# Two-layer graph network with neighbour sums formed by one-hot matmuls

A Trainium2 kernel in raw Bass, and a series of changes to it. Each change is traced through the code, then its result is given.

The kernel sums messages over edges twice: layer 0 adds gathered node rows to edge features, applies a ReLU and scatters the result with one-hot matmuls, and layer 1 works on node features held as three bfloat16 parts. With the inputs checked here `D` is 32, `D3` 96, `C` 98 and `G` 125, so the kernel has `NC` 77 and `NG` 75. Layer 1 is one software pipeline over steps `k`: the sync and GpSimd queues load and gather rows, the vector engine builds one-hot operands and adds PSUM results into `acc`, the tensor engine forms the count matmuls into `built`, the products into `applied` and the sums into `agg`, `slot_ps` and `put`, and the scalar engine copies `built` and `applied` out of PSUM. `built` is a ring of PSUM buffers, while `agg`, `slot_ps` and `put` share the one bank `shared`. Every hand-over between engines inside this pipeline is an explicit semaphore count such as `l_chunk`, `l_built`, `l_counts`, `l_sum`, `l_added` and `l_moved`.

## The inputs

The reference program's inputs, by name, type and shape:

~~~text
x: float32 [12500, 32]
src: int32 [400000]
dst: int32 [400000]
edge_attr_32: float32 [400000, 32]
L0_gnn_eps: float32 [1]
~~~

## The kernel

This version passes the check below. Parts that the changes do not touch are left out, as marked.

~~~python
import concourse.bass as bass
from concourse import mybir
from contextlib import ExitStack
F32, BF16, F16, I32, U32 = mybir.dt.float32, mybir.dt.bfloat16, mybir.dt.float16, mybir.dt.int32, mybir.dt.uint32
ALU = mybir.AluOpType
ACT = mybir.ActivationFunctionType
AX = mybir.AxisListType
P = 128
PARTS = 3
SPAN = 7
LN_EPS = 1e-5
ROUND = 12582912.0
def build(nc, x, src, dst, edge, eps, out, table, x1):
    N, D = x.shape
    E = src.shape[0]
    J = 25
    GE = P * J
    G = E // GE
    W = P
    C = -(-N // P)
    DE = D + 1
    D3 = PARTS * D
    TAIL = N - (P - 1) * C
    JG = 16
    NG = 3 * J
    NC = G - NG * JG // J
    CE0 = NG * JG * P
    KEYS = C * SPAN
    HK = KEYS // 2
    CH = 5
    HT = [13, J - 13]
    HS = [n * SPAN for n in HT]
    assert G * GE == E and G % 2 == 1 and NC <= P and C % 2 == 0 and CE0 + NC * GE == E and CE0 % GE == 0
    assert 0 < TAIL <= C and HK <= 512 and max(HS) <= P and J % CH == 0 and J - 1 <= C
    with ExitStack() as ctx:
        def allocators(stack):
            return (lambda name, shape, dt=F32: stack.enter_context(nc.sbuf_tensor(name, shape, dt)),
                    lambda name: stack.enter_context(nc.psum_tensor(name, [P, 512], F32)))
        sb, pb = allocators(ctx)
        def sem(name):
            return ctx.enter_context(nc.semaphore(name))
        iota_i = sb("iota_i", [P, P], I32)
        iota = sb("iota", [P, P])
        iota_b = sb("iota_b", [P, P], BF16)
        col_i = sb("col_i", [P, 1], I32)
        col = sb("col", [P, 1])
        high = sb("high", [P, 2])
        low = sb("low", [P, 2])
        ident = sb("ident", [P, P])
        fold = sb("fold", [D3, D])
        ones = sb("ones", [P, 1])
        zero_bf = sb("zero_bf", [P, P], BF16)
        eps_t = sb("eps_t", [P, 1])
        ln_eps = sb("ln_eps", [P, 1])
        acc = sb("acc", [D3, P * C + W])
        r_out = sb("r_out", [P, C])
        r_in = sb("r_in", [P, C])
        x_parts = sb("x_parts", [P, C, D3], BF16)
        hi_all = sb("hi_all", [P, J, NC])
        key_all = sb("key_all", [P, J, NC])
        first_i = sb("first_i", [J, NC], I32)
        first_g = sb("first_g", [1, NG], I32)
        place = sb("place", [max(HS), 2, NC])
        counted = sb("counted", [DE, G])
        count = sb("count", [DE, 1])
        lost = sb("lost", [DE, 1], I32)
        lost1 = sb("lost1", [1, 1], I32)
        s_const = sem("s_const")
# ... lines 69 to 79 left out
            def __init__(self, s):
                self.s, self.n = s, 0
            def __call__(self, ins):
                ins.then_inc(self.s, 1)
                self.n += 1
                return self.n
        V, A, PE = Tally(s_v), Tally(s_a), Tally(s_pe)
        def last_dim(ap, n):
            return ap.unsqueeze(2).to_broadcast([ap.shape[0], ap.shape[1], n])
        def tiles_of(ap, n):
            return ap.unsqueeze(1).to_broadcast([P, n, P])
        def load_indices(sp, g, n, src_d, dst_d, base_d, s):
            e0, ne = g * (n * P), n * P
            sp.dma_start(src_d, src[bass.ds(e0, ne)].rearrange("(p j) -> p j", p=P)).then_inc(s, 16)
            sp.dma_start(dst_d, dst[bass.ds(e0, ne)].rearrange("(p j) -> p j", p=P)).then_inc(s, 16)
            if base_d is not None:
                sp.dma_start(base_d, dst[bass.ds(e0, 1)].unsqueeze(0).to_broadcast([P, 1])).then_inc(s, 16)
        def load_edges(sp, g, edge_d, s):
            e0 = g * GE
            sp.dma_start(edge_d.rearrange("p j d -> p (j d)"),
                         edge[bass.ds(e0, GE), :].rearrange("(p j) d -> p (j d)", p=P)).then_inc(s, 16)
        def gathers(gp, n, nodes, rows_d, src_d, s):
            for j in range(n):
                gp.indirect_dma_start(
                    rows_d[:, j, :], None, nodes,
                    bass.IndirectOffsetOnAxis(ap=src_d[:, j:j + 1].bitcast(U32), axis=0),
                ).then_inc(s, 16)
        first_layer = ctx.enter_context(ExitStack())
        x_0 = first_layer.enter_context(nc.sbuf_tensor("x_0", [P, C, D], F32))
        with nc.Block() as block:
            @block.gpsimd
            def _(gp):
                gp.iota(iota_i[:, :], [[1, P]], base=0, channel_multiplier=0).then_inc(s_const, 1)
                gp.iota(col_i[:, :], [[0, 1]], base=0, channel_multiplier=1).then_inc(s_const, 1)
            @block.vector
            def _(ve):
                V(ve.memset(zero_bf[:, :], 0.0))
                V(ve.memset(ones[:, :], 1.0))
                V(ve.memset(ln_eps[:, :], LN_EPS))
                ve.wait_ge(s_const, 2)
                V(ve.tensor_copy(iota[:, :], iota_i[:, :]))
                V(ve.tensor_copy(iota_b[:, :], iota_i[:, :]))
                V(ve.tensor_copy(col[:, :], col_i[:, :]))
                for q, m in enumerate((D, SPAN)):
                    n = V(ve.tensor_scalar(high[:, q:q + 1], col_i[:, :], 0.5 - m / 2, 1.0 / m, ALU.add, ALU.mult))
                ve.wait_ge(s_v, n)
                n = V(ve.tensor_scalar(high[:, :], high[:, :], ROUND, ROUND, ALU.add, ALU.subtract))
                V(ve.tensor_scalar(ident[:, :], iota[:, :], col[:, 0:1], None, ALU.is_equal))
                ve.wait_ge(s_v, n)
                for q, m in enumerate((D, SPAN)):
                    n = V(ve.scalar_tensor_tensor(low[:, q:q + 1], high[:, q:q + 1], -float(m), col[:, :], ALU.mult, ALU.add))
                ve.wait_ge(s_v, n)
                V(ve.tensor_scalar(fold[:, :], iota[0:D3, 0:D], low[0:D3, 0:1], None, ALU.is_equal))
        n_const = V.n
        def layer_0():
            turns = G // 2
            def both(engine, step):
                with engine.Fori(0, turns) as i:
                    for slot in range(2):
                        step(i, slot, i * 2 + slot)
                step(turns, 0, G - 1)
            with ExitStack() as own:
                sb, pb = allocators(own)
                src_t = sb("src_t", [P, 2, J], I32)
                dst_t = sb("dst_t", [P, 2, J], I32)
                base_t = sb("base_t", [P, 2, 1], I32)
                edge_t = sb("edge_t", [P, 2, J, D])
                rows = sb("rows", [P, 2, J, D])
# ... lines 148 to 169 left out
                VG = 10
                TB = 512 // NC
                ROUNDS = [(what, t, min(TB, J - t)) for what in range(2) for t in range(0, J, TB)]
                def prepare_dve(ve):
                    def after(ins):
                        ve.wait_ge(s_v, V(ins))
# ... lines 176 to 214 left out
                with nc.Block() as block:
                    @block.vector
                    def _(ve):
                        nonlocal n_keys, n_bad, v0
                        n_keys, _, n_bad = prepare_dve(ve)
                        v0 = V.n
                        def step(i, slot, g):
                            v = g * VG + v0
                            ve.wait_ge(s_in[slot], (i + 1) * 64)
                            ve.tensor_scalar(rel[:, :], dst_t[:, slot, :], base_t[:, slot, 0:1], None, ALU.subtract).then_inc(s_v, 1)
                            base = ve.value_load(dst_t[0:1, slot, 0:1], min_val=0, max_val=N - 1)
                            ve.tensor_scalar(quot[:, :], src_t[:, slot, :], 0.5 - C / 2, 1.0 / C, ALU.add, ALU.mult).then_inc(s_v, 1)
                            ve.wait_ge(s_v, v + 2)
                            ve.tensor_scalar(s_hi[:, :], quot[:, :], ROUND, ROUND, ALU.add, ALU.subtract).then_inc(s_v, 1)
                            ve.wait_ge(s_v, v + 3)
                            ve.scalar_tensor_tensor(s_lo[:, :], s_hi[:, :], -float(C), src_t[:, slot, :], ALU.mult, ALU.add).then_inc(s_v, 1)
                            ve.tensor_tensor(hi_hot[:, :, :], tiles_of(iota[:, :], J), last_dim(s_hi[:, :], P), ALU.is_equal).then_inc(s_v, 1)
                            ve.wait_ge(s_v, v + 4)
                            ve.tensor_tensor(lo_hot[:, :, :], tiles_of(iota[:, :], J)[:, :, 0:C], last_dim(s_lo[:, :], C), ALU.is_equal).then_inc(s_v, 1)
                            ve.tensor_tensor(dst_hot[:, :, :], tiles_of(iota[:, :], J), last_dim(rel[:, :], W), ALU.is_equal).then_inc(s_v, 1)
                            ve.wait_ge(s_rows[slot], (i + 1) * (16 * J))
                            ve.tensor_tensor(edge_t[:, slot, :, :], edge_t[:, slot, :, :], rows[:, slot, :, :], ALU.add).then_inc(s_v, 1)
                            ve.wait_ge(s_agg, g + 1)
                            window = acc[0:DE, bass.ds(base, W)]
                            ve.tensor_tensor(window, window, agg[:, :], ALU.add).then_inc(s_v, 1)
                            ve.tensor_reduce(counted[D:DE, bass.ds(g, 1)], agg[D:DE, :], AX.X, ALU.add).then_inc(s_v, 1)
                        both(ve, step)
                    @block.sync
                    def _(sp):
                        def load(g, slot):
                            load_indices(sp, g, J, src_t[:, slot, :], dst_t[:, slot, :], base_t[:, slot, :], s_in[slot])
                            load_edges(sp, g, edge_t[:, slot, :, :], s_in[slot])
                        for slot in range(2):
                            load(slot, slot)
                        sp.dma_start(c_dst[:, :, :].rearrange("g j p -> g (j p)"), dst[CE0:E].rearrange("(g e) -> g e", e=GE)).then_inc(s_prep, 16)
                        sp.dma_start(c_src[:, :, :].rearrange("g j p -> g (j p)"), src[CE0:E].rearrange("(g e) -> g e", e=GE)).then_inc(s_prep, 16)
                        with nc.allow_non_contiguous_dma(reason="one index of each tile, once"):
                            sp.dma_start(first_i[:, :], dst[CE0:E].rearrange("(g j p) -> j g p", p=P, j=J)[:, :, 0]).then_inc(s_prep, 16)
                            sp.dma_start(first_g[:, :], dst[0:CE0].rearrange("(a g e) -> a g e", a=1, e=JG * P)[:, :, 0]).then_inc(s_prep, 16)
                        sp.dma_start(eps_t[:, :], eps.unsqueeze(0).to_broadcast([P, 1])).then_inc(s_x, 16)
                        sp.wait_ge(s_v, n_const + 1)
                        sp.dma_start(x_0[0:P - 1, :, :], x[0:(P - 1) * C, :].rearrange("(p c) d -> p c d", c=C)).then_inc(s_x, 16)
                        sp.dma_start(x_0[P - 1:P, 0:TAIL, :], x[(P - 1) * C:N, :].unsqueeze(0)).then_inc(s_x, 16)
                        def refill(i, slot, g):
                            sp.wait_ge(s_a, g + (len(ROUNDS) + 1))
                            load(g + 2, slot)
                        with sp.Fori(0, turns - 1) as i:
                            for slot in range(2):
                                refill(i, slot, i * 2 + slot)
                        refill(turns - 1, 0, G - 3)
                    @block.gpsimd
                    def _(gp):
                        for h in range(2):
                            gp.iota(pick_i[:, h, :], [[1, max(HT)], [0, SPAN]], base=h * HT[0], channel_multiplier=0).then_inc(s_const, 1)
                        def step(i, slot, g):
                            gp.wait_ge(s_in[slot], (i + 1) * 64)
                            gp.sem_inc(s_mark, 1)
                            gathers(gp, J, x[:, :], rows[:, slot, :, :], src_t[:, slot, :], s_rows[slot])
                        both(gp, step)
                    @block.scalar
                    def _(sc):
                        for k, (what, t, m) in enumerate(ROUNDS):
                            sc.wait_ge(s_pe, k + 1)
                            A(sc.activation((hi_all, key_all)[what][:, t:t + m, :],
                                            turn[k % 2][:, 0:m * NC].rearrange("p (t g) -> p t g", g=NC), ACT.Copy))
                        def step(i, slot, g):
                            sc.wait_ge(s_v, g * VG + (v0 + 8))
                            sc.activation(msg[:, :, 0:D], edge_t[:, slot, :, :], ACT.Relu).then_inc(s_a, 1)
                        both(sc, step)
                    @block.tensor
                    def _(te):
                        te.wait_ge(s_v, n_const)
                        te.matmul(hist[:, :], zero_bf[:, :], zero_bf[:, 0:C], start=True, stop=False)
                        prepare_pe(te)
                        def step(i, slot, g):
                            te.wait_ge(s_v, g * VG + (v0 + 6))
                            for j in range(J):
                                te.matmul(hist[:, :], hi_hot[:, j, :], lo_hot[:, j, :], start=False, stop=False)
                            te.wait_ge(s_a, g + (len(ROUNDS) + 1))
                            for j in range(J):
                                last = te.matmul(agg[:, :], msg[:, j, :], dst_hot[:, j, :], start=(j == 0), stop=(j == J - 1))
                            last.then_inc(s_agg, 1)
                        both(te, step)
                        PE(te.matmul(hist[:, :], zero_bf[:, :], zero_bf[:, 0:C], start=False, stop=True))
                V.n += VG * G
                A.n += G
                with nc.Block() as block:
                    @block.vector
                    def _(ve):
                        ve.wait_ge(s_v, V.n)
                        n = V(ve.tensor_reduce(count[D:DE, :], counted[D:DE, :], AX.X, ALU.add))
                        ve.wait_ge(s_v, n)
                        V(ve.tensor_scalar(lost[D:DE, :], count[D:DE, :], float(E), None, ALU.not_equal))
                general_sums(0, x[:, :], J, DE, (src_t, dst_t, rows, rel, dst_hot, agg), edge_t, msg)
        n_keys = n_bad = v0 = 0
        def layer_1():
            LAST = max(NC + 1, NG)
            pairs = min(NC, NG) // 2 - 1
            def each(engine, step, last):
                step(0, 0, 0)
                step(1, 1, 0)
                with engine.Fori(0, pairs) as i:
                    for slot in range(2):
                        step(i * 2 + (2 + slot), slot, i + 1)
                for k in range(2 + 2 * pairs, last + 1):
                    step(k, k % 2, k // 2)
            def within(k, lo, hi):
                return not isinstance(k, int) or lo <= k <= hi
            with ExitStack() as own:
                sb, pb = allocators(own)
                src_t = sb("src_1", [P, 2, JG], I32)
                dst_t = sb("dst_1", [P, 2, JG], I32)
                base_t = sb("base_1", [P, 2, 1], I32)
                rows = sb("rows_1", [P, 2, JG, D3], BF16)
                rel = sb("rel_1", [P, JG])
                dst_hot = sb("dst_hot_1", [P, JG, W], BF16)
                reach = sb("reach", [P, 2, NG])
                ends = sb("ends", [P, 2])
                outside = sb("outside", [P, 1])
                hi_g = sb("hi_g", [P, 2, J])
                key_g = sb("key_g", [P, 2, J])
                hi_hot = sb("hi_hot_1", [P, 2, CH, P], BF16)
                key_hot = sb("key_hot", [P, 2, CH, KEYS], BF16)
                counts = sb("counts", [P, 2, C, J * SPAN], BF16)
                prod = sb("prod", [D3, J * SPAN])
                slots = sb("slots", [max(HS), 2, D])
                place_hot = sb("place_hot", [max(HS), 2, W])
                built = [own.enter_context(nc.psum_tensor(f"built{k}", [P, 2, 512], F32)) for k in range(3)]
                applied = pb("applied")[0:D3, 0:J * SPAN]
                shared = pb("shared")
                agg = shared[0:D3, 0:W]
                small = shared[:, W:512]
                slot_ps = small[0:max(HS), 0:2 * D]
                put = small[0:D, 2 * D:2 * D + W]
                key_iota = sb("key_iota", [P, KEYS], F16)[:, :]
                l_in = [sem(f"l_in{k}") for k in range(2)]
                l_rows = [sem(f"l_rows{k}") for k in range(2)]
                l_hot = sem("l_hot")
                l_rel = sem("l_rel")
                l_keys = sem("l_keys")
                l_chunk = sem("l_chunk")
                l_place = sem("l_place")
                l_added = sem("l_added")
                l_moved = sem("l_moved")
                l_sum = sem("l_sum")
                l_built = sem("l_built")
                l_applied = sem("l_applied")
                l_slot = sem("l_slot")
                l_put = sem("l_put")
                l_counts = sem("l_counts")
                l_reach = sem("l_reach")
                l_prod = sem("l_prod")
                l_iota = sem("l_iota")
                iota_k = dst_hot[:, :, :].rearrange("p j w -> p (j w)")[:, 0:2 * KEYS].bitcast(I32)
                RING = [t % 3 for t in range(J - 1)] + [1]
                def since(t):
                    return next(d for d in range(1, J) if RING[(t - d) % J] == RING[t])
                def counts_of(slot, t):
                    return (counts[:, slot, :, t * SPAN:(t + 1) * SPAN].rearrange("p (h c) d -> p h c d", h=2),
                            built[RING[t]][:, :, 0:HK].rearrange("p h (c d) -> p h c d", d=SPAN))
                with nc.Block() as block:
                    @block.sync
                    def _(sp):
                        def step(g, slot, use):
                            if within(g, 2, NG):
                                sp.wait_ge(l_rows[slot], use * (16 * JG))
                                sp.wait_ge(l_hot, g - 1)
                            load_indices(sp, g, JG, src_t[:, slot, :], dst_t[:, slot, :], base_t[:, slot, :], l_in[slot])
                        each(sp, step, NG - 1)
                    @block.gpsimd
                    def _(gp):
                        gp.iota(iota_k, [[1, KEYS]], base=0, channel_multiplier=0).then_inc(l_iota, 1)
                        def step(g, slot, use):
                            gp.wait_ge(l_in[slot], (use + 1) * 48)
                            gp.sem_inc(s_mark, 1)
                            if within(g, 2, NG):
                                gp.wait_ge(l_sum, g - 1)
                                gp.sem_inc(s_mark, 1)
                            gathers(gp, JG, table[:, :], rows[:, slot, :, :], src_t[:, slot, :], l_rows[slot])
                        each(gp, step, NG - 1)
                    @block.vector
                    def _(ve):
                        ve.wait_ge(l_iota, 1)
                        ve.tensor_copy(key_iota, iota_k).then_inc(l_iota, 1)
                        ve.wait_ge(l_iota, 2)
                        ve.sem_inc(l_moved, 1)
                        def step(k, slot, use):
# ... lines 402 to 405 left out
                            HJ = JG // 2
                            def dst_hots(j0, j1):
                                return ve.tensor_tensor(dst_hot[:, j0:j1, :], tiles_of(iota_b[:, :], j1 - j0),
                                                        last_dim(rel[:, j0:j1], W), ALU.is_equal)
                            def chunk(q):
                                if not building:
                                    return
                                r = (slot + q) % 2
                                if not (isinstance(k, int) and k * J + q * CH < 2 * CH):
                                    ve.wait_ge(l_built, k * J + (q * CH - CH))
                                ve.tensor_tensor(hi_hot[:, r, :, :], tiles_of(iota_b[:, :], CH), last_dim(hi_g[:, slot, q * CH:(q + 1) * CH], P), ALU.is_equal)
                                for t in range(CH):
                                    last = ve.tensor_scalar(key_hot[:, r, t, :], key_iota, key_g[:, slot, q * CH + t:q * CH + t + 1], None, ALU.is_equal)
                                last.then_inc(l_chunk, 1)
                            if building:
                                ve.tensor_copy(hi_g[:, slot, :], hi_all[:, :, bass.ds(k, 1)].squeeze(2)).then_inc(l_keys, 1)
                                ve.tensor_copy(key_g[:, slot, :], key_all[:, :, bass.ds(k, 1)].squeeze(2)).then_inc(l_keys, 1)
                                ve.wait_ge(l_keys, k * 2 + 2)
                            chunk(0)
                            if hot:
                                if within(k, 1, NG - 1):
                                    ve.wait_ge(l_hot, k)
                                ve.wait_ge(l_in[slot], (use + 1) * 48)
                                ve.tensor_scalar(rel[:, :], dst_t[:, slot, :], base_t[:, slot, 0:1], None, ALU.subtract).then_inc(l_rel, 1)
                            if adding:
                                base = ve.value_load(first_g[0:1, bass.ds(k - 1, 1)], min_val=0, max_val=N - 1)
                                ve.wait_ge(l_sum, k)
                                if within(k, 2, NG):
                                    ve.wait_ge(l_moved, k - 1)
                                window = acc[:, bass.ds(base, W)]
                                ve.tensor_tensor(window, window, agg[:, :], ALU.add).then_inc(l_added, 1)
                            if hot:
                                ve.wait_ge(l_rel, k + 1)
                                ve.tensor_reduce(reach[:, 0:1, bass.ds(k, 1)].squeeze(2), rel[:, :], AX.X, ALU.max).then_inc(l_reach, 1)
                                ve.tensor_reduce(reach[:, 1:2, bass.ds(k, 1)].squeeze(2), rel[:, :], AX.X, ALU.min).then_inc(l_reach, 1)
                            chunk(1)
                            if hot:
                                dst_hots(0, HJ)
                            chunk(2)
                            if placing:
                                for h in range(2):
                                    ve.tensor_scalar(place_hot[0:HS[h], h, :], iota[0:HS[h], :], place[0:HS[h], h, bass.ds(k - 2, 1)], None, ALU.is_equal)
                                ve.wait_ge(l_slot, k - 1)
                                for h in range(2):
                                    last = ve.tensor_copy(slots[0:HS[h], h, :], slot_ps[0:HS[h], h * D:(h + 1) * D])
                                last.then_inc(l_place, 1)
                            chunk(3)
                            if hot:
                                dst_hots(HJ, JG).then_inc(l_hot, 1)
                            chunk(4)
                            if placing:
                                first = ve.value_load(first_i[0:1, bass.ds(k - 2, 1)], min_val=0, max_val=N - 1)
                                ve.wait_ge(l_put, k - 1)
                                ve.wait_ge(l_added, k if within(k, 2, NG) else NG)
                                window = acc[0:D, bass.ds(first, W)]
                                ve.tensor_tensor(window, window, put, ALU.add).then_inc(l_moved, 1)
                        each(ve, step, LAST)
                    @block.scalar
                    def _(sc):
                        def step(k, slot, use):
                            if within(k, 0, NC - 1):
                                for t in range(J):
                                    if t == 0 and within(k, 2, NC - 1):
                                        sc.wait_ge(l_applied, k - 1)
                                    sc.wait_ge(l_built, k * J + (t + 1))
                                    sc.activation(*counts_of(slot, t), ACT.Copy).then_inc(l_counts, 1)
                            if within(k, 1, NC):
                                sc.wait_ge(l_applied, k)
                                if within(k, 2, NC):
                                    sc.wait_ge(l_slot, k - 1)
                                sc.activation(prod[:, :], applied[:, :], ACT.Copy).then_inc(l_prod, 1)
                        each(sc, step, LAST)
                    @block.tensor
                    def _(te):
                        def step(k, slot, use):
                            other = 1 - slot
                            other_use = use + slot
                            gathered = within(k, 1, NG)
                            building = within(k, 0, NC - 1)
                            applying = within(k, 1, NC)
                            placing = within(k, 2, NC + 1)
                            for t in range(J):
                                if building:
                                    r = (slot + t // CH) % 2
                                    if t % CH == 0:
                                        te.wait_ge(l_chunk, k * (J // CH) + (t // CH + 1))
                                    if not (isinstance(k, int) and k * J + t < since(t)):
                                        te.wait_ge(l_counts, k * J + (t + 1 - since(t)))
                                    for h in range(2):
                                        last = te.matmul(built[RING[t]][:, h, 0:HK], hi_hot[:, r, t % CH, :],
                                                         key_hot[:, r, t % CH, h * HK:(h + 1) * HK], start=True, stop=True)
                                    last.then_inc(l_built, 1)
                                if gathered and t == 0:
                                    te.wait_ge(l_rows[other], other_use * (16 * JG))
                                    te.wait_ge(l_hot, k)
                                    if within(k, 2, NG):
                                        te.wait_ge(l_added, k - 1)
                                        te.wait_ge(l_moved, k - 1)
                                    for j in range(JG):
                                        last = te.matmul(agg[:, :], rows[:, other, j, :], dst_hot[:, j, :], start=(j == 0), stop=(j == JG - 1))
                                    last.then_inc(l_sum, 1)
                                if applying and t > 0:
                                    if t == 1:
                                        te.wait_ge(l_counts, k * J)
                                        if within(k, 2, NC):
                                            te.wait_ge(l_prod, k - 1)
                                    for c in range(C * (t - 1) // (J - 1), C * t // (J - 1)):
                                        last = te.matmul(applied[:, :], x_parts[:, c, :], counts[:, other, c, :], start=(c == 0), stop=(c == C - 1))
                                    if t == J - 1:
                                        last.then_inc(l_applied, 1)
                                if placing and t == 4:
                                    te.wait_ge(l_prod, k - 1)
                                    te.wait_ge(l_added, k if gathered else NG)
                                    te.wait_ge(l_moved, k - 1)
                                    for h in range(2):
                                        last = te.matmul(slot_ps[0:HS[h], h * D:(h + 1) * D], prod[:, h * HS[0]:h * HS[0] + HS[h]],
                                                         fold[:, :], start=True, stop=True)
                                    last.then_inc(l_slot, 1)
                                if placing and t == 18:
                                    te.wait_ge(l_place, k - 1)
                                    for h in range(2):
                                        last = te.matmul(put, slots[0:HS[h], h, :], place_hot[0:HS[h], h, :], start=(h == 0), stop=(h == 1))
                                    last.then_inc(l_put, 1)
                        each(te, step, LAST)
                with nc.Block() as block:
                    @block.vector
                    def _(ve):
                        ve.wait_ge(l_reach, 2 * NG)
                        V(ve.tensor_reduce(ends[:, 0:1], reach[:, 0, :], AX.X, ALU.max))
                        ve.wait_ge(s_v, V(ve.tensor_reduce(ends[:, 1:2], reach[:, 1, :], AX.X, ALU.min)))
                        ve.wait_ge(s_v, V(ve.tensor_scalar(outside[:, :], ends[:, 0:1], float(W - 1), None, ALU.is_gt)))
                        V(ve.scalar_tensor_tensor(outside[:, :], ends[:, 1:2], 0.0, outside[:, :], ALU.is_lt, ALU.add))
                        ve.wait_ge(s_pe, PE.n + 1)
                        V(ve.scalar_tensor_tensor(lost1[:, :], small[0:1, 0:1], 0.0, lost1[:, :], ALU.is_gt, ALU.max))
                    @block.tensor
                    def _(te):
                        te.wait_ge(s_v, V.n - 1)
                        PE(te.matmul(small[0:1, 0:1], outside[:, :], ones[:, :], start=True, stop=True))
                general_sums(1, table[:, :], CH, D3, (src_t, dst_t, rows, rel, dst_hot, agg), None, None)
        def general_sums(layer, nodes, n, M, buffers, edge_t, msg):
# ... lines 546 to 550 left out
            B = 2 if layer == 0 else 1
            IN = 48 if layer == 0 else 32
            VT = B + 3 * C
            with nc.Block() as block:
                def when_lost(engine):
                    engine.wait_ge(s_v, v0)
                    said = engine.value_load(lost[D:DE, 0:1], min_val=0, max_val=1)
                    if layer == 1:
                        said = said + engine.value_load(lost1[:, :], min_val=0, max_val=1)
                    return engine.If(said > 0)
                @block.sync
                def _(sp):
                    with when_lost(sp):
                        with sp.Fori(0, groups) as g:
                            sp.wait_ge(g_v, g * VT + 1)
                            load_indices(sp, g, n, src_t[:, 0, 0:n], dst_t[:, 0, 0:n], None, g_in)
                            if layer == 0:
                                load_edges(sp, g, edge_t[:, 0, :, :], g_in)
                @block.gpsimd
                def _(gp):
                    with when_lost(gp):
                        with gp.Fori(0, groups) as g:
                            gp.wait_ge(g_in, (g + 1) * IN)
                            gp.sem_inc(s_mark, 1)
                            gathers(gp, n, nodes, rows[:, 0, :, :], src_t[:, 0, :], g_rows)
                @block.vector
                def _(ve):
                    with when_lost(ve):
                        ve.memset(acc[:, :], 0.0).then_inc(g_v, 1)
                        with ve.Fori(0, groups) as g:
                            v = g * VT + 1
                            ve.wait_ge(g_in, (g + 1) * IN)
                            ve.tensor_copy(rel[:, 0:n], dst_t[:, 0, 0:n]).then_inc(g_v, 1)
                            if layer == 0:
                                ve.wait_ge(g_rows, (g + 1) * (16 * n))
                                ve.tensor_tensor(edge_t[:, 0, :, :], edge_t[:, 0, :, :], rows[:, 0, :, :], ALU.add).then_inc(g_v, 1)
                            with ve.Fori(0, C) as w:
                                u = v + B + w * 3
                                ve.wait_ge(g_v, u)
                                ve.tensor_tensor(dst_hot[:, 0:n, :], tiles_of(iota[:, :], n), last_dim(rel[:, 0:n], W), ALU.is_equal).then_inc(g_v, 1)
                                ve.wait_ge(g_v, u + 1)
                                ve.tensor_scalar(rel[:, 0:n], rel[:, 0:n], float(W), None, ALU.subtract).then_inc(g_v, 1)
                                ve.wait_ge(g_pe, g * C + w + 1)
                                window = acc[0:M, bass.ds(w * W, W)]
                                ve.tensor_tensor(window, window, agg[0:M, :], ALU.add).then_inc(g_v, 1)
                if layer == 0:
                    @block.scalar
                    def _(sc):
                        with when_lost(sc):
                            with sc.Fori(0, groups) as g:
                                sc.wait_ge(g_v, g * VT + 3)
                                sc.activation(msg[:, :, 0:D], edge_t[:, 0, :, :], ACT.Relu).then_inc(g_a, 1)
                @block.tensor
                def _(te):
                    with when_lost(te):
                        with te.Fori(0, groups) as g:
                            if layer == 0:
                                te.wait_ge(g_a, g + 1)
                            else:
                                te.wait_ge(g_rows, (g + 1) * (16 * n))
                            te.sem_inc(s_mark, 1)
                            with te.Fori(0, C) as w:
                                te.wait_ge(g_v, g * VT + w * 3 + (B + 2))
                                for j in range(n):
                                    lhs = msg[:, j, :] if layer == 0 else rows[:, 0, j, :]
                                    last = te.matmul(agg[0:M, :], lhs, dst_hot[:, j, :], start=(j == 0), stop=(j == n - 1))
                                last.then_inc(g_pe, 1)
        def in_steps(steps):
            tallies = {"vector": V, "scalar": A, "tensor": PE}
# ... lines 620 to 624 left out
            with nc.Block() as block:
                for engine, register in (("vector", block.vector), ("scalar", block.scalar),
# ... lines 627 to 630 left out
                    @register
                    def _(eng, mine=mine, engine=engine):
                        for _, name, after, issue in mine:
                            for a in after:
                                eng.wait_ge(*done[a])
                            if engine in tallies:
                                tallies[engine](issue(eng))
                            else:
                                issue(eng)
        def finish(layer, x_n):
            K, TC = (DE, 14) if layer == 0 else (D3, 5)
            rounds = [(c, min(TC, C - c)) for c in range(0, C, TC)]
            CUT = -(-len(rounds) // 2)
            with ExitStack() as own:
# ... lines 645 to 653 left out
                steps = []
                def add(engine, name, after, issue):
                    steps.append((engine, name, after, issue))
                def turned(te, k):
                    c0, n = rounds[k]
                    for t in range(n):
                        c = c0 + t
                        last = te.transpose(turn[k % 4][:, t * K:(t + 1) * K], acc[0:K, c:c + (P - 1) * C + 1:C], ident[0:K, 0:K])
                    return last
# ... lines 663 to 673 left out
                for h, (c0, c1, last_round) in enumerate(parts):
                    def wide(ap, c0=c0, c1=c1):
                        return ap[:, c0:c1].unsqueeze(2).to_broadcast([P, c1 - c0, D])
                    def of(t, c0=c0, c1=c1):
                        return t[:, c0:c1, 0:D]
                    def cols(t, c0=c0, c1=c1):
                        return t[:, c0:c1]
                    q = []
                    def step(engine, name, after, issue, h=h, q=q):
                        q.append((engine, f"{name} {'ab'[h]}", [f"{a} {'ab'[h]}" if isinstance(a, str) else f"{a[0]}" for a in after], issue))
                    last_sums = (f"sums {last_round}",)
# ... lines 685 to 709 left out
                            def cut(c0=c0, c1=c1, n=n):
                                return x_parts[:, c0:c1, n * D:(n + 1) * D]
# ... lines 712 to 728 left out
                    def ready(ve):
                        ve.wait_ge(s_x, 48)
                        return ve.tensor_scalar(eps_t[:, :], eps_t[:, :], 2.0, None, ALU.add)
# ... lines 732 to 735 left out
                    def ready(ve):
                        ve.wait_ge(s_x, 64)
                        return ve.memset(scale[:, :], 1.0)
# ... lines 739 to 749 left out
                def all_stored(sp, n=stored[0]):
                    sp.wait_ge(s_out, n)
# ... lines 752 to 754 left out
        hist = first_layer.enter_context(nc.psum_tensor("hist", [P, 512], F32))[:, 0:C]
# ... lines 756 to 759 left out
        with nc.sbuf_tensor("x_1", [P, C, D], F32) as x_1:
            finish(1, x_1)
_INS = ['x', 'src', 'dst', 'edge_attr_32', 'L0_gnn_eps']
def kernel(**inputs):
# ... lines 764 to 769 left out
    for name in _INS:
        a = _np.ascontiguousarray(inputs[name])
        arrays[f"in_{name}"] = a
        args.append(nc.dram_tensor(f"in_{name}", a.shape, _mybir.dt.from_np(a.dtype), kind="ExternalInput").ap())
    n, d = inputs['x'].shape
    out = nc.dram_tensor("out", (n, d), _mybir.dt.float32, kind="ExternalOutput").ap()
    padded = -(-n // P) * P
    table = nc.dram_tensor("table", (padded, PARTS * d), _mybir.dt.bfloat16, kind="Internal").ap()
    x1 = nc.dram_tensor("x1", (padded, d), _mybir.dt.float32, kind="Internal").ap()
# ... lines 779 to 782 left out
~~~

## The check

Each version is built for the chip and then run in the instruction-level simulator with its race detector on. The run must end, and the outputs must be finite and agree with the reference within bounds. A version can fail by a data race (a PSUM bank conflict among them), a semaphore race, a deadlock, NaN or inf, wrong values, a read of memory that it has not written, or a refusal by the build. The simulator fills memory that was never written with NaN and refuses most reads of bytes that still belong to an earlier tile.

## Change 1, to the kernel above

~~~diff
--- before.py
+++ after.py
@@ -7,7 +7,7 @@
 AX = mybir.AxisListType
 P = 128
 PARTS = 3
-SPAN = 7
+SPAN = 8
 LN_EPS = 1e-5
 ROUND = 12582912.0
 def build(nc, x, src, dst, edge, eps, out, table, x1):
@@ -339,11 +339,10 @@
                 prod = sb("prod", [D3, J * SPAN])
                 slots = sb("slots", [max(HS), 2, D])
                 place_hot = sb("place_hot", [max(HS), 2, W])
-                built = [own.enter_context(nc.psum_tensor(f"built{k}", [P, 2, 512], F32)) for k in range(3)]
+                built = [own.enter_context(nc.psum_tensor(f"built{k}", [P, 2, 512], F32)) for k in range(2)]
                 applied = pb("applied")[0:D3, 0:J * SPAN]
-                shared = pb("shared")
-                agg = shared[0:D3, 0:W]
-                small = shared[:, W:512]
+                agg = pb("agg_1")[0:D3, 0:W]
+                small = pb("small")
                 slot_ps = small[0:max(HS), 0:2 * D]
                 put = small[0:D, 2 * D:2 * D + W]
                 key_iota = sb("key_iota", [P, KEYS], F16)[:, :]
@@ -366,12 +365,9 @@
                 l_prod = sem("l_prod")
                 l_iota = sem("l_iota")
                 iota_k = dst_hot[:, :, :].rearrange("p j w -> p (j w)")[:, 0:2 * KEYS].bitcast(I32)
-                RING = [t % 3 for t in range(J - 1)] + [1]
-                def since(t):
-                    return next(d for d in range(1, J) if RING[(t - d) % J] == RING[t])
                 def counts_of(slot, t):
                     return (counts[:, slot, :, t * SPAN:(t + 1) * SPAN].rearrange("p (h c) d -> p h c d", h=2),
-                            built[RING[t]][:, :, 0:HK].rearrange("p h (c d) -> p h c d", d=SPAN))
+                            built[(slot + t) % 2][:, :, 0:HK].rearrange("p h (c d) -> p h c d", d=SPAN))
                 with nc.Block() as block:
                     @block.sync
                     def _(sp):
@@ -489,10 +485,10 @@
                                     r = (slot + t // CH) % 2
                                     if t % CH == 0:
                                         te.wait_ge(l_chunk, k * (J // CH) + (t // CH + 1))
-                                    if not (isinstance(k, int) and k * J + t < since(t)):
-                                        te.wait_ge(l_counts, k * J + (t + 1 - since(t)))
+                                    if not (isinstance(k, int) and k * J + t < 2):
+                                        te.wait_ge(l_counts, k * J + (t - 1))
                                     for h in range(2):
-                                        last = te.matmul(built[RING[t]][:, h, 0:HK], hi_hot[:, r, t % CH, :],
+                                        last = te.matmul(built[(slot + t) % 2][:, h, 0:HK], hi_hot[:, r, t % CH, :],
                                                          key_hot[:, r, t % CH, h * HK:(h + 1) * HK], start=True, stop=True)
                                     last.then_inc(l_built, 1)
                                 if gathered and t == 0:
@@ -500,7 +496,6 @@
                                     te.wait_ge(l_hot, k)
                                     if within(k, 2, NG):
                                         te.wait_ge(l_added, k - 1)
-                                        te.wait_ge(l_moved, k - 1)
                                     for j in range(JG):
                                         last = te.matmul(agg[:, :], rows[:, other, j, :], dst_hot[:, j, :], start=(j == 0), stop=(j == JG - 1))
                                     last.then_inc(l_sum, 1)
@@ -515,7 +510,6 @@
                                         last.then_inc(l_applied, 1)
                                 if placing and t == 4:
                                     te.wait_ge(l_prod, k - 1)
-                                    te.wait_ge(l_added, k if gathered else NG)
                                     te.wait_ge(l_moved, k - 1)
                                     for h in range(2):
                                         last = te.matmul(slot_ps[0:HS[h], h * D:(h + 1) * D], prod[:, h * HS[0]:h * HS[0] + HS[h]],
~~~

`SPAN` becomes 8, `built` shrinks to two alternating buffers, and `agg` and `small` get separate PSUM tensors, with two waits dropped. Two things are to be checked: whether each `built[(slot + t) % 2]` is rewritten only after the scalar copy counted by `l_counts` has read it, and whether every vector read of `agg`, `slot_ps` and `put` stays ordered against tensor writes without the deleted `l_moved` and `l_added` waits.

`J` is 25, which is odd, so `(slot + t) % 2` is the parity of T = 25k + t, and matmul and `counts_of` both use it. Before pair T the tensor engine waits for `l_counts` at T - 1, which covers copies 0 to T - 2, and copy T - 2 is the last reader of that buffer. Copy T waits for `l_built` at T + 1. With `SPAN` 8, `HK` is 392 and fits 512 columns. Each buffer is rewritten only after its read.

`agg_1` and `small` are each 512 FP32 columns, one 2 KiB bank. In step k `agg` is rewritten after `l_added` reaches k - 1, the add of step k - 1. The matmuls into `slot_ps` wait for `l_moved` at k - 1; the initial `ve.sem_inc(l_moved, 1)` makes that the `put` read of step k - 1. The `slots` copies wait for `l_slot`, `put` is written after `l_place`, and its read waits for `l_put`. The two deleted waits ordered `agg` against `small`, which no longer share a bank. Every read stays ordered.

Verdict: it passes the check.

Result: the version passed the check.

## Change 2, on top of change 1

~~~diff
--- before.py
+++ after.py
@@ -21,16 +21,16 @@
     DE = D + 1
     D3 = PARTS * D
     TAIL = N - (P - 1) * C
-    JG = 16
-    NG = 3 * J
-    NC = G - NG * JG // J
+    JG = 17
+    NC = (E // P - JG) // (J + JG)
+    NG = NC + 1
     CE0 = NG * JG * P
     KEYS = C * SPAN
     HK = KEYS // 2
     CH = 5
     HT = [13, J - 13]
     HS = [n * SPAN for n in HT]
-    assert G * GE == E and G % 2 == 1 and NC <= P and C % 2 == 0 and CE0 + NC * GE == E and CE0 % GE == 0
+    assert G * GE == E and G % 2 == 1 and NC % 2 == 0 and NC <= P and CE0 + NC * GE == E and CE0 % GE == 0
     assert 0 < TAIL <= C and HK <= 512 and max(HS) <= P and J % CH == 0 and J - 1 <= C
     with ExitStack() as ctx:
         def allocators(stack):
@@ -44,7 +44,7 @@
         iota_b = sb("iota_b", [P, P], BF16)
         col_i = sb("col_i", [P, 1], I32)
         col = sb("col", [P, 1])
-        high = sb("high", [P, 2])
+        low_i = sb("low_i", [P, 2], I32)
         low = sb("low", [P, 2])
         ident = sb("ident", [P, P])
         fold = sb("fold", [D3, D])
@@ -120,14 +120,11 @@
                 V(ve.tensor_copy(iota[:, :], iota_i[:, :]))
                 V(ve.tensor_copy(iota_b[:, :], iota_i[:, :]))
                 V(ve.tensor_copy(col[:, :], col_i[:, :]))
-                for q, m in enumerate((D, SPAN)):
-                    n = V(ve.tensor_scalar(high[:, q:q + 1], col_i[:, :], 0.5 - m / 2, 1.0 / m, ALU.add, ALU.mult))
+                V(ve.tensor_scalar(low_i[:, 0:1], col_i[:, :], D - 1, None, ALU.bitwise_and))
+                n = V(ve.tensor_scalar(low_i[:, 1:2], col_i[:, :], SPAN - 1, None, ALU.bitwise_and))
                 ve.wait_ge(s_v, n)
-                n = V(ve.tensor_scalar(high[:, :], high[:, :], ROUND, ROUND, ALU.add, ALU.subtract))
                 V(ve.tensor_scalar(ident[:, :], iota[:, :], col[:, 0:1], None, ALU.is_equal))
-                ve.wait_ge(s_v, n)
-                for q, m in enumerate((D, SPAN)):
-                    n = V(ve.scalar_tensor_tensor(low[:, q:q + 1], high[:, q:q + 1], -float(m), col[:, :], ALU.mult, ALU.add))
+                n = V(ve.tensor_copy(low[:, :], low_i[:, :]))
                 ve.wait_ge(s_v, n)
                 V(ve.tensor_scalar(fold[:, :], iota[0:D3, 0:D], low[0:D3, 0:1], None, ALU.is_equal))
         n_const = V.n
@@ -308,15 +305,14 @@
                 general_sums(0, x[:, :], J, DE, (src_t, dst_t, rows, rel, dst_hot, agg), edge_t, msg)
         n_keys = n_bad = v0 = 0
         def layer_1():
-            LAST = max(NC + 1, NG)
-            pairs = min(NC, NG) // 2 - 1
+            LAST = NC + 1
             def each(engine, step, last):
                 step(0, 0, 0)
                 step(1, 1, 0)
-                with engine.Fori(0, pairs) as i:
+                with engine.Fori(0, NC // 2 - 1) as i:
                     for slot in range(2):
                         step(i * 2 + (2 + slot), slot, i + 1)
-                for k in range(2 + 2 * pairs, last + 1):
+                for k in range(NC, last + 1):
                     step(k, k % 2, k // 2)
             def within(k, lo, hi):
                 return not isinstance(k, int) or lo <= k <= hi
@@ -364,7 +360,7 @@
                 l_reach = sem("l_reach")
                 l_prod = sem("l_prod")
                 l_iota = sem("l_iota")
-                iota_k = dst_hot[:, :, :].rearrange("p j w -> p (j w)")[:, 0:2 * KEYS].bitcast(I32)
+                iota_k = counts[:, 1, 0:SPAN, :].rearrange("p a b -> p (a b)")[:, 0:2 * KEYS].bitcast(I32)
                 def counts_of(slot, t):
                     return (counts[:, slot, :, t * SPAN:(t + 1) * SPAN].rearrange("p (h c) d -> p h c d", h=2),
                             built[(slot + t) % 2][:, :, 0:HK].rearrange("p h (c d) -> p h c d", d=SPAN))
@@ -496,6 +492,7 @@
                                     te.wait_ge(l_hot, k)
                                     if within(k, 2, NG):
                                         te.wait_ge(l_added, k - 1)
+                                        te.wait_ge(l_moved, k - 1)
                                     for j in range(JG):
                                         last = te.matmul(agg[:, :], rows[:, other, j, :], dst_hot[:, j, :], start=(j == 0), stop=(j == JG - 1))
                                     last.then_inc(l_sum, 1)
@@ -510,6 +507,7 @@
                                         last.then_inc(l_applied, 1)
                                 if placing and t == 4:
                                     te.wait_ge(l_prod, k - 1)
+                                    te.wait_ge(l_added, k if gathered else NG)
                                     te.wait_ge(l_moved, k - 1)
                                     for h in range(2):
                                         last = te.matmul(slot_ps[0:HS[h], h * D:(h + 1) * D], prod[:, h * HS[0]:h * HS[0] + HS[h]],
~~~

This resizes the groups through `JG`, `NC` and `NG`, simplifies `each`, computes `low` by bit masks, moves `iota_k` into `counts`, and adds two tensor-engine waits. Two things are to be checked: whether the `counts` slice holds all `KEYS` integers and is copied to `key_iota` before scalar writes reach it, and whether `each` and `within` run every step of `NC` and `NG` once with matching semaphore counts.

`counts[:, 1, 0:SPAN, :]` covers 8 rows of 200 bfloat16 values, 1600 in all, and `KEYS` = 784 integers need 1568. The vector engine waits for `l_iota` at 1, copies to `key_iota`, and waits for 2 before `each` begins. The scalar engine first writes slot 1 in step 1, after `l_built` reaches 26. Those matmuls wait for `l_chunk` at 6, and chunks are built only after the second `l_iota` wait. The integers fit and are copied first.

`E // P` is 3125, so `NC` is 74 and `NG` 75; 75 × 17 × 128 + 74 × 3200 equals `E`. `each` runs steps 0 and 1, 36 trips covering 2 to 73, then 74, and also 75 where `last` is `LAST`. Inside the loop `within` returns true, and every printed range contains 2 to 73. Slot and `use` are k's parity and half, so 48 and 16 × 17 per use match. The new `l_moved` wait at `t == 0` asks for k - 1, which the vector engine has raised by the end of its step k - 1. At `t == 4` the new `l_added` wait needs the step's add, which needs `l_sum` from `t == 0` and no chunk beyond `chunk(0)`. The steps and counts agree.

Verdict: it passes the check.

Result: the version passed the check.

## Change 3, to the kernel above

~~~diff
--- before.py
+++ after.py
@@ -427,6 +427,7 @@
                                     ve.wait_ge(l_hot, k)
                                 ve.wait_ge(l_in[slot], (use + 1) * 48)
                                 ve.tensor_scalar(rel[:, :], dst_t[:, slot, :], base_t[:, slot, 0:1], None, ALU.subtract).then_inc(l_rel, 1)
+                            chunk(1)
                             if adding:
                                 base = ve.value_load(first_g[0:1, bass.ds(k - 1, 1)], min_val=0, max_val=N - 1)
                                 ve.wait_ge(l_sum, k)
@@ -438,7 +439,6 @@
                                 ve.wait_ge(l_rel, k + 1)
                                 ve.tensor_reduce(reach[:, 0:1, bass.ds(k, 1)].squeeze(2), rel[:, :], AX.X, ALU.max).then_inc(l_reach, 1)
                                 ve.tensor_reduce(reach[:, 1:2, bass.ds(k, 1)].squeeze(2), rel[:, :], AX.X, ALU.min).then_inc(l_reach, 1)
-                            chunk(1)
                             if hot:
                                 dst_hots(0, HJ)
                             chunk(2)
@@ -513,7 +513,7 @@
                                         last = te.matmul(applied[:, :], x_parts[:, c, :], counts[:, other, c, :], start=(c == 0), stop=(c == C - 1))
                                     if t == J - 1:
                                         last.then_inc(l_applied, 1)
-                                if placing and t == 4:
+                                if placing and t == 7:
                                     te.wait_ge(l_prod, k - 1)
                                     te.wait_ge(l_added, k if gathered else NG)
                                     te.wait_ge(l_moved, k - 1)
~~~

The vector engine now issues `chunk(1)` before adding `agg` into `acc`, and the tensor engine's `slot_ps` matmuls move from `t == 4` to `t == 7`. Two things are to be checked: whether the waits among `l_chunk`, `l_added`, `l_slot` and `l_place` still form no cycle, and whether `chunk(1)` overwrites its half of `hi_hot` and `key_hot` only after the matmuls counted by `l_built` have read it.

In step k the vector engine issues `chunk(0)`, `rel`, `chunk(1)` and then the add, which waits for `l_sum` at k. The tensor engine raises `l_sum` at `t == 0`, which needs `chunk(0)` and vector work of step k - 1. Its matmuls up to `t` = 7 need `chunk(1)`, and the vector engine issues that before the add. At `t == 7` it waits for `l_added` at k, raised by that add. `chunk(2)` needs `l_built` at 25k + 5, so only `t` = 0 to 4. The `slots` copies then wait for `l_slot` from `t == 7`, and `put` at `t == 18` waits for their `l_place`. Each wait points to something earlier, so there is no circle.

Chunk number Q = 5k + q uses half Q % 2, which chunk Q - 2 used before. For `chunk(1)` the wait `k * J + (q * CH - CH)` is 25k, so every count matmul of step k - 1 is done, including `t` = 20 to 24, which read this half. In step 0 the wait is skipped, and that half has no earlier reader. The half is free when it is rewritten.

Verdict: it passes the check.

Result: the version passed the check.

## Change 4, to the kernel above

~~~diff
--- before.py
+++ after.py
@@ -515,7 +515,6 @@
                                         last.then_inc(l_applied, 1)
                                 if placing and t == 4:
                                     te.wait_ge(l_prod, k - 1)
-                                    te.wait_ge(l_added, k if gathered else NG)
                                     te.wait_ge(l_moved, k - 1)
                                     for h in range(2):
                                         last = te.matmul(slot_ps[0:HS[h], h * D:(h + 1) * D], prod[:, h * HS[0]:h * HS[0] + HS[h]],
~~~

The change deletes the tensor engine's `l_added` wait ahead of the `slot_ps` matmuls at `t == 4`. Two things are to be checked: whether the vector engine's read of `agg` is ordered before those matmuls write the same bank of `shared`, and whether the `start=True` matmuls into `slot_ps` find the accumulation in `agg` already complete.

`shared` is one 2 KiB bank: `agg` is its columns 0 to 127 on partitions 0 to 95, and the first `slot_ps` matmul writes columns from 128 on partitions 0 to 90. In step 2, the first placing step, the vector engine issues `chunk(0)`, `rel` and then the add that reads `agg`. The furthest point of the vector engine that the tensor engine has waited for before `t == 4` is `l_chunk` at 11, from `chunk(0)`. Its wait on `l_moved` asks for 1, which the initial `ve.sem_inc(l_moved, 1)` gave, and `l_prod` comes from the scalar engine. `chunk(1)`, issued after the add, is waited for only at `t` = 5. Nothing puts the read of `agg` before the write of `slot_ps`.

The 16 `agg` matmuls are issued at `t == 0` on the same engine, and matmuls complete in program order, so the sum is complete; `start=True` clears bits and keeps data. That place holds.

The Trainium skill, in "PSUM — Partial Sum Buffer", says two engines in one bank and quadrant at once collide even on disjoint columns. Three quadrants are common here, so the access races.

Verdict: it fails with a data race.

Result: the version failed with a data race.

~~~text
PsumBankConflict: PSUM bank conflict (core 0): PE WRITE(shared) and the earlier DVE READ(shared) both use PSUM bank 7, partitions 0-31, and nothing orders them: the earlier instruction is DVE instruction #1402 and engine PE is only synchronized with DVE instructions through #1400. Two engines may not access one 2048-byte PSUM bank within the same 32-partition quadrant at the same time, reads included and whether or not their bytes overlap (here partitions 0-95 on DVE and 0-90 on PE): the bank is one single-ported RAM per partition and the hardware does not arbitrate. On trn2 the NEFF runs to completion and NRT reports TRAINIUM_NC_ERROR_TYPE_PSUM_COLLISION (NRT_EXEC_COMPLETED_WITH_ERR, code 1004), a colliding read can return corrupted data and a colliding Activation or DVE write is mostly dropped; measured for every pairing of a PE write, an Activation read or write and a DVE read or write in one block, clean across quadrants and across banks. Order the two with a semaphore wait, or put them on different banks. (neuron-cc's scheduler fences such pairs, in a pass concourse does not run; Tile serializes the accesses to each PSUM bank.)
[cut]
~~~

## Change 5, to the kernel above

~~~diff
--- before.py
+++ after.py
@@ -427,6 +427,7 @@
                                     ve.wait_ge(l_hot, k)
                                 ve.wait_ge(l_in[slot], (use + 1) * 48)
                                 ve.tensor_scalar(rel[:, :], dst_t[:, slot, :], base_t[:, slot, 0:1], None, ALU.subtract).then_inc(l_rel, 1)
+                            chunk(1)
                             if adding:
                                 base = ve.value_load(first_g[0:1, bass.ds(k - 1, 1)], min_val=0, max_val=N - 1)
                                 ve.wait_ge(l_sum, k)
@@ -438,7 +439,6 @@
                                 ve.wait_ge(l_rel, k + 1)
                                 ve.tensor_reduce(reach[:, 0:1, bass.ds(k, 1)].squeeze(2), rel[:, :], AX.X, ALU.max).then_inc(l_reach, 1)
                                 ve.tensor_reduce(reach[:, 1:2, bass.ds(k, 1)].squeeze(2), rel[:, :], AX.X, ALU.min).then_inc(l_reach, 1)
-                            chunk(1)
                             if hot:
                                 dst_hots(0, HJ)
                             chunk(2)
@@ -500,7 +500,6 @@
                                     te.wait_ge(l_hot, k)
                                     if within(k, 2, NG):
                                         te.wait_ge(l_added, k - 1)
-                                        te.wait_ge(l_moved, k - 1)
                                     for j in range(JG):
                                         last = te.matmul(agg[:, :], rows[:, other, j, :], dst_hot[:, j, :], start=(j == 0), stop=(j == JG - 1))
                                     last.then_inc(l_sum, 1)
@@ -515,7 +514,6 @@
                                         last.then_inc(l_applied, 1)
                                 if placing and t == 4:
                                     te.wait_ge(l_prod, k - 1)
-                                    te.wait_ge(l_added, k if gathered else NG)
                                     te.wait_ge(l_moved, k - 1)
                                     for h in range(2):
                                         last = te.matmul(slot_ps[0:HS[h], h * D:(h + 1) * D], prod[:, h * HS[0]:h * HS[0] + HS[h]],
~~~

The vector engine now issues `chunk(1)` before adding `agg`, and the tensor engine loses its `l_moved` wait before the `agg` matmuls and its `l_added` wait before the `slot_ps` matmuls. Two things are to be checked: whether the vector read of `agg` is ordered before `slot_ps` is written in the `shared` bank, and whether the previous step's read of `put` is ordered before `agg` is rewritten.

In step 2 the vector engine issues `chunk(0)`, `rel`, `chunk(1)` and then the add that reads `agg`. The tensor engine reaches `t == 4` after `l_chunk` at 11, which is `chunk(0)`, and waits there for `l_prod` and for `l_moved` at 1, which the initial `ve.sem_inc(l_moved, 1)` supplied. It looks at `chunk(1)` only at `t` = 5, and that chunk now precedes the add anyway. So `slot_ps`, partitions 0 to 90, can be written while the vector engine reads `agg`, partitions 0 to 95, in the one bank of `shared`.

The step's `agg` matmuls at `t == 0` come after the wait for `l_chunk` at 5k + 1. The vector engine issues that `chunk(0)` after the `put` read of step k - 1, and its queue is strict FIFO. Gathering steps end at 75 and building steps at 76, so every rewrite of `agg` has this wait, and that place holds without `l_moved`.

The Trainium skill, in "PSUM — Partial Sum Buffer", forbids a tensor write and a vector read in one bank and quadrant together. The unordered pair is a race.

Verdict: it fails with a data race.

Result: the version failed with a data race.

~~~text
PsumBankConflict: PSUM bank conflict (core 0): PE WRITE(shared) and the earlier DVE READ(shared) both use PSUM bank 7, partitions 0-31, and nothing orders them: the earlier instruction is DVE instruction #1408 and engine PE is only synchronized with DVE instructions through #1400. Two engines may not access one 2048-byte PSUM bank within the same 32-partition quadrant at the same time, reads included and whether or not their bytes overlap (here partitions 0-95 on DVE and 0-90 on PE): the bank is one single-ported RAM per partition and the hardware does not arbitrate. On trn2 the NEFF runs to completion and NRT reports TRAINIUM_NC_ERROR_TYPE_PSUM_COLLISION (NRT_EXEC_COMPLETED_WITH_ERR, code 1004), a colliding read can return corrupted data and a colliding Activation or DVE write is mostly dropped; measured for every pairing of a PE write, an Activation read or write and a DVE read or write in one block, clean across quadrants and across banks. Order the two with a semaphore wait, or put them on different banks. (neuron-cc's scheduler fences such pairs, in a pass concourse does not run; Tile serializes the accesses to each PSUM bank.)
[cut]
~~~
